# A change to a kernel

A Trainium2 kernel in raw Bass. Each change is traced through the code before it is run; then its result is given, and at the end why.

## The inputs

From the reference program:

~~~python
kernel_name = 'mk_audio_tower_d1_tok_audfeat256_r4_fd2af5'
~~~

The reference program's inputs, by name, type and shape:

~~~text
x: float32 [32, 750, 64]
L0_tok_w: float32 [5, 1, 64]
L0_tok_b: float32 [64]
L0_tok_gamma: float32 [64]
L0_tok_beta: float32 [64]
L0_tok_alpha: float32 [64]
L0_attn_f_in_w: float32 [256, 64]
L0_attn_f_conv_w: float32 [128, 4]
L0_attn_f_conv_b: float32 [128]
L0_attn_f_xproj_w: float32 [48, 128]
L0_attn_f_dt_w: float32 [128, 16]
L0_attn_f_dt_b: float32 [128]
L0_attn_f_A_log: float32 [128, 16]
L0_attn_f_D: float32 [128]
L0_attn_f_out_w: float32 [64, 128]
L0_attn_b_in_w: float32 [256, 64]
L0_attn_b_conv_w: float32 [128, 4]
L0_attn_b_conv_b: float32 [128]
L0_attn_b_xproj_w: float32 [48, 128]
L0_attn_b_dt_w: float32 [128, 16]
L0_attn_b_dt_b: float32 [128]
L0_attn_b_A_log: float32 [128, 16]
L0_attn_b_D: float32 [128]
L0_attn_b_out_w: float32 [64, 128]
L0_ffn_gate_w: float32 [64, 8]
L0_ffn_gate_b: float32 [8]
L0_ffn_W1: float32 [8, 64, 128]
L0_ffn_b1: float32 [8, 128]
L0_ffn_W2: float32 [8, 128, 64]
L0_ffn_b2: float32 [8, 64]
~~~

## The kernel

This version passes the check below. Parts that the changes do not touch are left out, as marked.

~~~python
from contextlib import ExitStack
import concourse.bass as bass
from concourse import mybir
ALU = mybir.AluOpType
ACT = mybir.ActivationFunctionType
AX = mybir.AxisListType
F32 = mybir.dt.float32
P = 128
CLIPS, TOKENS, CH = 32, 375, 64
PAIRS = CLIPS // 2
TAPS = 5
DIN, NSTATE, RANK, CTAPS = 128, 16, 16, 4
ND, NN = 32, 4
DG, NG = DIN // ND, NSTATE // NN
UNITS = 4
STEPS = UNITS * DG
EXPERTS, HID = 8, 128
AHEAD = 2
LOG_MARGIN = 2.0 ** -23
CHUNKS, CT = 3, 125
COLS = {}
for _name, _n in (("tok_w", TAPS), ("tok_b", 1), ("gamma", 1), ("beta", 1), ("alpha", 1), ("conv_b", 2), ("dt_b", 2),
                  ("D", 2), ("a_log", 2 * DG * NG), ("b1", EXPERTS), ("eps_clip", 1), ("eps_ln", 1), ("one", 1)):
    COLS[_name] = (sum(n for _, n in COLS.values()), _n)
NCOLS = sum(n for _, n in COLS.values())
def wait(eng, semaphore, count):
    if not isinstance(count, int) or count > 0:
        eng.wait_ge(semaphore, count)
def load_constants(nc, ctx, d):
    shapes = {
        "cols": [P, NCOLS], "ident": [P, P], "center": [P, P], "average": [P, P],
# ... lines 32 to 35 left out
def token_phase(nc, c, h, w, d):
    with ExitStack() as ctx:
# ... lines 38 to 56 left out
        ps_conv = ctx.enter_context(nc.psum_tensor("ps_conv", [P, 2, 512], F32))
        ps_stat = ctx.enter_context(nc.psum_tensor("ps_stat", [P, 2, 512], F32))
        ps_wdt = ctx.enter_context(nc.psum_tensor("ps_wdt", [P, 2, 512], F32))
# ... lines 60 to 78 left out
        def col(name, k=0, rows=P):
            at = COLS[name][0] + k
            return c["cols"][0][0:rows, at:at + 1]
        block = ctx.enter_context(nc.Block())
        @block.sync
        def _(sp):
            for name in ("cols", "ident"):
# ... lines 86 to 90 left out
            with sp.Fori(0, PAIRS // 2) as i:
# ... lines 92 to 94 left out
        def _(act):
            for name in ("center", "average"):
# ... lines 97 to 103 left out
            act.preload_act_table_set("natural_log_exp_and_others")
            act.sem_inc(slot_free, 2)
            act.wait_ge(consts_in, 64)
            with act.Fori(0, PAIRS // 2) as i:
                for k in range(2):
                    act.wait_ge(x_free, 2 * i + k + 3)
                    act.activation(h[:, 2 * i + k, :], ps_conv[:, k, 0:TOKENS], ACT.Identity,
                                   bias=col("tok_b")).then_inc(slot_free, 1)
            act.wait_ge(weights_in, 144)
            act.activation(w["decay"][:, 0, :], col2(c, "a_log"), ACT.Exp).then_inc(act_weights, 1)
            act.activation(c["wo"][0][:], c["wo"][0][:], ACT.Copy, scale=0.5).then_inc(act_weights, 1)
            act.wait_ge(wdt_ready, 1)
            act.activation(w["wdt"][:], ps_wdt[:, :, 0:DIN], ACT.Copy).then_inc(act_weights, 1)
            act.wait_ge(var_ready, 1)
            act.activation(lnv[:], ps_stat[:, 1, 0:PAIRS], ACT.Ln, bias=col("eps_clip")).then_inc(rstd_steps, 1)
# ... lines 119 to 122 left out
        def _(pe):
            pe.wait_ge(taps_made, TAPS)
            with pe.Fori(0, PAIRS // 2) as i:
                for k in range(2):
                    pe.wait_ge(x_in[k], 16 * i + 16)
                    pe.wait_ge(slot_free, 2 * i + k + 1)
                    for t, (parity, at) in enumerate(((1, 0), (0, 1), (1, 1), (0, 2), (1, 2))):
                        mm = pe.matmul(ps_conv[:, k, 0:TOKENS], tap[:, t, :], x[:, k, parity, at:at + TOKENS],
                                       start=(t == 0), stop=(t == TAPS - 1))
                    mm.then_inc(x_free, 1)
            pe.wait_ge(weights_in, 144)
            for r in range(2):
                mm = pe.matmul(ps_wdt[:, r, 0:DIN], xdt[:, r, :], dtw[:, r, :], start=True, stop=True)
            mm.then_inc(wdt_ready, 1)
# ... lines 137 to 143 left out
        def _(v):
            v.memset(x[:, :, :, 0:TOKENS + 2:TOKENS + 1], 0.0).then_inc(x_free, 2)
            v.wait_ge(consts_in, 64)
            for t in range(TAPS):
                v.tensor_scalar(tap[:, t, :], c["ident"][0][:], col("tok_w", t), None, ALU.mult).then_inc(taps_made, 1)
            with v.Fori(0, PAIRS) as i:
# ... lines 150 to 164 left out
            v.tensor_scalar(scale[:], scale[:], col("gamma"), None, ALU.mult).then_inc(dve, 1)
# ... lines 166 to 168 left out
            v.tensor_scalar(shift[:], shift[:], col("beta"), None, ALU.add).then_inc(dve, 1)
            v.wait_ge(dve, 7)
            with v.Fori(0, PAIRS // 2) as i:
                for k in range(2):
# ... lines 173 to 177 left out
                    v.tensor_scalar(neg[:, k, :], tile, 0.0, col("alpha"), ALU.min, ALU.mult).then_inc(neg_made, 1)
# ... lines 179 to 182 left out
        def _(g):
# ... lines 184 to 188 left out
            for r in range(2):
                g.tensor_scalar(w["skip"][:, r, :], c["ident"][0][:], col("D", r), None, ALU.mult).then_inc(pool_weights, 1)
# ... lines 191 to 193 left out
def col2(c, name):
    at, n = COLS[name]
    return c["cols"][0][:, at:at + n]
def stage_jobs(s, has_next, has_before):
    jobs = []
    if has_next:
        jobs += {0: ["cen"], 1: ["var"], 3: ["x0", "z0"], 4: ["x1", "z1"], 5: ["x2", "z2"], 6: ["x3", "z3"],
                 7: ["dt0", "dt1"], 8: ["dt2", "dt3"], 9: ["bc0"], 10: ["bc1"], 11: ["bc2"], 12: ["bc3"]}.get(s, [])
    if s == 2 and has_before:
# ... lines 203 to 206 left out
def pair_jobs(has_next, has_before):
    return [j for s in range(STEPS) for j in stage_jobs(s, has_next, has_before)]
PROLOGUE = [j for j in pair_jobs(True, False) if j != "out0"]
N_PRO, N_FIRST, N_MID = len(PROLOGUE), len(pair_jobs(True, False)), len(pair_jobs(True, True))
class Jobs:
    def __init__(self, names, base, parity):
        self.names, self.base, self.parity = names, base, parity
    def number(self, job):
        return self.base + self.names.index(job)
    def bank(self, job):
        return (self.parity + self.names.index(job)) % 2
def jobs_of(pair, has_next, has_before):
    assert N_MID % 2 == 0
    if not has_before:
        return Jobs(pair_jobs(has_next, False), N_PRO, N_PRO % 2)
    return Jobs(pair_jobs(has_next, True), N_PRO + N_FIRST + N_MID * (pair - 1), (N_PRO + N_FIRST) % 2)
# ... lines 223 to 225 left out
def mamba_phase(nc, c, h, w, bc_dram, dl_dram):
    with ExitStack() as ctx:
        def sb(name, shape, dt=F32):
            return ctx.enter_context(nc.sbuf_tensor(name, shape, dt))
        def ps(name, shape):
            return ctx.enter_context(nc.psum_tensor(name, shape, F32))
        def sem(name):
            return ctx.enter_context(nc.semaphore("m_" + name))
        T = TOKENS
        PAD = CTAPS - 1
# ... lines 236 to 238 left out
        un = sb("un", [P, T + 2 * PAD])
# ... lines 240 to 254 left out
        ps_du = ps("ps_du", [P, 2, 512])
        ps_y = ps("ps_y", [P, 512])
        ps_job = ps("ps_job", [P, 2, 512])
        ps_b = ps("ps_b", [P, 3 * 512])
# ... lines 259 to 284 left out
        def const(name):
            return c[name][0]
        def col(name, k=0):
            at = COLS[name][0] + k
            return c["cols"][0][:, at:at + 1]
        def decay_col(r, g, n):
            at = r * DG * NG + g * NG + n
            return w["decay"][:, 1, at:at + 1]
# ... lines 293 to 296 left out
        def run_pairs(prologue, pair_body, tail, engine):
            prologue()
            pair_body(0, 0, jobs_of(0, True, False), True, False)
            with engine.Fori(0, (PAIRS - 2) // 2) as i:
                for k in range(2):
                    q = 2 * i + 1 + k
                    pair_body(q, (1 + k) % 2, jobs_of(q, True, True), True, True)
            q = PAIRS - 1
            pair_body(q, q % 2, jobs_of(q, False, True), False, True)
            tail()
# ... lines 307 to 309 left out
        def _(sp):
            def stack(q):
                sp.wait_ge(un_ready, q + 1)
                for b in range(2):
                    rows = un[CH * b:CH * b + CH]
                    sp.dma_start(two[0:CH, b, :], rows).then_inc(two_in, 16)
                    sp.dma_start(two[CH:P, b, 0:T + 2 * PAD - 2], rows[:, 2:]).then_inc(two_in, 16)
# ... lines 317 to 324 left out
            def read_delta(q, k, u):
                if u == 0:
                    sp.wait_ge(dl_out, 16 * (q + 1))
                wait(sp, decay_ready, DG * (UNITS * q + u - 1))
# ... lines 329 to 332 left out
            def read_states(q, k, u, first, buf, arrived, used):
                if u == 0:
                    sp.wait_ge(bc_out, 16 * (q + 1))
                wait(sp, used, DG * (UNITS * q + u - 1))
# ... lines 337 to 343 left out
            def prologue():
                numbers["of"] = PROLOGUE_JOBS
                stack(0)
                write(0, 0)
                for read in (read_delta, read_b, read_c):
                    read(0, 0, 0)
            def pair_body(q, k, jobs, has_next, has_before):
                numbers["of"] = jobs
                read_delta(q, k, 1)
                read_b(q, k, 1)
                if has_next:
                    stack(q + 1)
                read_c(q, k, 1)
                for u in (2, 3):
                    for read in (read_delta, read_b, read_c):
                        read(q, k, u)
                if has_next:
                    write(q + 1, 1 - k)
                    for read in (read_delta, read_b, read_c):
                        read(q + 1, 1 - k, 0)
            run_pairs(prologue, pair_body, lambda: None, sp)
        @block.tensor
        def _(pe):
            def project(jobs, name, q, kq):
# ... lines 368 to 378 left out
                wait(pe, job_taken, jobs.number(name) - 1)
                out = ps_job[:, jobs.bank(name), 0:T]
                if name == "cen":
                    products = [(const("center")[:], h[:, q, :])]
                elif name == "var":
                    products = [(const("average")[:], sq[:])]
                elif kind == "x":
                    starts = (0, 1) if r == 0 else (PAD + 1, PAD)
                    products = [(w["wk"][:, r, i, :], two[:, b, at:at + T]) for i, at in enumerate(starts)]
                elif kind == "z":
                    products = [(const("wz")[:, r, :], two[:, b, PAD:PAD + T])]
                elif kind == "dt":
                    products = [(w["wdt"][:, r, :], xs[:, kq, u, :])]
                elif kind == "bc":
                    out = out[0:2 * NSTATE]
                    products = [(const("wbc")[:, r, :], xs[:, kq, u, :])]
                else:
                    products = [(const("wo")[:, r, b, :], yz[:, r, :]) for r in range(2)]
                for i, (weight, moving) in enumerate(products):
                    mm = pe.matmul(out, weight, moving, start=(i == 0), stop=(i == len(products) - 1))
                mm.then_inc(job_ready, 1)
            def replicate_du(step, q, k, s):
                u, g = divmod(s, DG)
                pe.wait_ge(du_ready, q + 1)
                wait(pe, drive_ready, step - 1)
                pe.matmul(ps_du[:, s % 2, 0:T], const("sel_d")[:, g, :], du[:, k, u, :], start=True,
                          stop=True).then_inc(du_rep, 1)
            def sum_states(step, unit, k, s):
                u, g = divmod(s, DG)
                if g == 1:
                    wait(pe, gated, unit)
# ... lines 410 to 412 left out
                for n in range(NG):
                    for back in (1, 0):
                        rows = slice(ND * (g - back), ND * (g - back) + ND)
                        mm = pe.matmul(ps_y[rows, 0:T], const("sum_n")[:], st[:, (s - back) % 4, n, :], start=False,
                                       stop=(n == NG - 1), skip_group_check=True)
                mm.then_inc(summed, 2)
            def prologue():
                pe.wait_ge(zeroed, 1)
                for name in PROLOGUE:
                    project(PROLOGUE_JOBS, name, 0, 0)
                replicate_du(0, 0, 0, 0)
            def pair_body(q, k, jobs, has_next, has_before):
                for s in range(STEPS):
                    step = STEPS * q + s
                    if s + 1 < STEPS:
                        replicate_du(step + 1, q, k, s + 1)
                    elif has_next:
                        replicate_du(step + 1, q + 1, 1 - k, 0)
                    for name in stage_jobs(s, has_next, has_before):
                        if name == "out1":
                            project(jobs, name, q - 1, None)
                        elif name == "out0":
                            project(jobs, name, q, None)
                        else:
                            project(jobs, name, q + 1, 1 - k)
                    if s > 1 and s % 2 == 1:
                        sum_states(step - 2, UNITS * q + (s - 2) // DG, k, s - 2)
                    elif s == 1 and has_before:
                        sum_states(step - 2, UNITS * q - 1, 1 - k, STEPS - 1)
# ... lines 442 to 445 left out
            run_pairs(prologue, pair_body, tail, pe)
        @block.scalar
        def _(act):
            def take(jobs, name, out, func=ACT.Copy, bias=None):
                act.wait_ge(job_ready, jobs.number(name) + 1)
                bank = ps_job[0:out.shape[0], jobs.bank(name), 0:T]
                if bias is None:
                    act.activation(out, bank, func).then_inc(job_taken, 1)
                else:
                    act.activation(out, bank, func, bias=bias).then_inc(job_taken, 1)
            def do_job(jobs, name, q, k):
# ... lines 457 to 461 left out
                elif name == "var":
                    take(jobs, name, sq[:], ACT.Ln, col("eps_ln"))
                    act.wait_ge(job_taken, jobs.number(name) + 1)
                    act.activation(rstd[:], sq[:], ACT.Exp, scale=-0.5).then_inc(rstd_ready, 1)
                elif kind == "x":
                    take(jobs, name, xs[:, k, u, :], ACT.Identity, col("conv_b", u % 2))
                elif kind == "z":
                    if u == 0:
                        wait(act, gated, UNITS * (q - 1))
                    take(jobs, name, sz[:, k, u, :])
                elif kind == "dt":
                    take(jobs, name, pre[:, u, :], ACT.Identity, col("dt_b", u % 2))
                elif kind == "bc":
                    if u == 0:
                        wait(act, bc_out, 16 * q)
                    take(jobs, name, bc[:, u, :])
                elif kind == "out":
                    wait(act, added, 2 * q + u - 1)
                    take(jobs, name, res[:, u, :])
            def silus(jobs, k):
                act.preload_act_table_set("silu_and_others")
# ... lines 483 to 485 left out
                act.preload_act_table_set("natural_log_exp_and_others")
            def softplus_steps(jobs, q, k):
# ... lines 488 to 493 left out
                wait(act, dl_out, 16 * q)
                act.activation(dl[:], tmp[:], ACT.Ln, bias=col("one")).then_inc(softplus, 1)
            def decays(step, q, s):
# ... lines 497 to 499 left out
                wait(act, state_ready, step - 3)
# ... lines 501 to 504 left out
            def prologue():
                act.preload_act_table_set("natural_log_exp_and_others")
                for name in PROLOGUE:
                    do_job(PROLOGUE_JOBS, name, 0, 0)
                    if name == "z3":
                        silus(PROLOGUE_JOBS, 0)
                    if name == "dt3":
                        softplus_steps(PROLOGUE_JOBS, 0, 0)
                act.wait_ge(zeroed, 1)
                for s in range(AHEAD):
                    decays(s, 0, s)
            def pair_body(q, k, jobs, has_next, has_before):
                for s in range(STEPS):
                    step = STEPS * q + s
                    if s + AHEAD < STEPS:
                        decays(step + AHEAD, q, s + AHEAD)
                    elif has_next:
                        decays(step + AHEAD, q + 1, s + AHEAD - STEPS)
                    for name in stage_jobs(s, has_next, has_before):
                        if name == "out1":
                            do_job(jobs, name, q - 1, None)
                        elif name == "out0":
                            do_job(jobs, name, q, None)
                        else:
                            do_job(jobs, name, q + 1, 1 - k)
                    if has_next and s == 6:
                        silus(jobs, 1 - k)
                    if has_next and s == 8:
                        softplus_steps(jobs, q + 1, 1 - k)
            def tail():
                do_job(TAIL_JOBS, "out1", PAIRS - 1, None)
            run_pairs(prologue, pair_body, tail, act)
        @block.vector
        def _(v):
            def normalize(q):
                v.wait_ge(rstd_ready, q + 1)
                wait(v, two_in, 64 * q)
                v.tensor_tensor(un[:, PAD:PAD + T], cen[:], rstd[:], ALU.mult).then_inc(un_ready, 1)
# ... lines 543 to 551 left out
            def scan(step, q, s):
# ... lines 553 to 557 left out
                wait(v, state_ready, step)
# ... lines 559 to 564 left out
                wait(v, summed, step - 3)
# ... lines 566 to 573 left out
            def prologue():
                v.memset(dec[:, :, 0:NG * T + 1:T], 0.0)
                v.memset(un[:, 0:PAD], 0.0)
                v.memset(un[:, PAD + T:], 0.0).then_inc(zeroed, 1)
                v.wait_ge(zeroed, 1)
                normalize(0)
                delta(0, 0)
            def pair_body(q, k, jobs, has_next, has_before):
                for s in range(STEPS):
                    step = STEPS * q + s
                    u = s // DG
                    scan(step, q, s)
                    if s % DG == 1:
                        if u > 0:
                            read = {1: "out1" if has_before else None, 3: "out0"}.get(u)
                            gate(UNITS * q + u - 1, k, u - 1, None if read is None else jobs.number(read) + 1)
                        elif has_before:
                            gate(UNITS * q - 1, 1 - k, UNITS - 1, None)
                    if has_next and s == 1:
                        normalize(q + 1)
                    if has_next and s == 11:
                        delta(q + 1, 1 - k)
# ... lines 596 to 598 left out
            run_pairs(prologue, pair_body, tail, v)
        @block.gpsimd
        def _(g):
# ... lines 602 to 612 left out
            def prologue():
                drive_input(0, 0)
            def pair_body(q, k, jobs, has_next, has_before):
                for s in range(STEPS):
                    b = {3: 1 if has_before else None, 12: 0}.get(s)
                    if b is not None:
                        g.wait_ge(job_taken, jobs.number(f"out{b}") + 1)
                    weight_states(STEPS * q + s, q, s)
                    if b is not None:
                        add(q - b, b)
                    if has_next and s == 11:
                        drive_input(q + 1, 1 - k)
            def tail():
                g.wait_ge(job_taken, TAIL_JOBS.base + 1)
                add(PAIRS - 1, 1)
                g.wait_ge(added, 2 * PAIRS)
            run_pairs(prologue, pair_body, tail, g)
def expert_phase(nc, c, h, d, out):
    with ExitStack() as ctx:
        def sb(name, shape):
            return ctx.enter_context(nc.sbuf_tensor(name, shape, F32))
        def ps(name, shape):
            return ctx.enter_context(nc.psum_tensor(name, shape, F32))
        def sem(name):
            return ctx.enter_context(nc.semaphore("e_" + name))
        T, E, R = TOKENS, EXPERTS, 2 * CHUNKS
        w1 = sb("w1", [P, 2, E, HID])
        w2 = sb("w2", [HID, E, CH])
        b2 = sb("b2", [R * E, R * CH])
        gate_w = sb("gate_w", [P, 2, E])
        gate_b = sb("gate_b", [P, R, E])
        rank = sb("rank", [P, R, E])
        cen = sb("cen2", [P, T])
        sq = sb("sq2", [P, T])
        rstd = sb("rstd2", [P, T])
        un = sb("un2", [P, 2, T])
        hc = sb("hc", [P, T])
        act_h = sb("act_h", [P, 2, E, T])
        lg = sb("lg", [CT, R, E])
        pr = sb("pr", [CT, R, E])
        hit = sb("hit", [CT, R, E])
        one1 = sb("one1", [CT, R, E])
        one2 = sb("one2", [CT, R, E])
        mx = sb("mx", [CT, R])
        cw = sb("cw", [CT, 2, R, E])
        cwt = sb("cwt", [R * E, CT])
# ... lines 659 to 669 stand in the diff
        sq_ready = sem("sq_ready")
        var_ready = sem("var_ready")
        var_taken = sem("var_taken")
        rstd_ready = sem("rstd_ready")
        un_ready = sem("un_ready")
        logits_ready = sem("logits_ready")
        shifted = sem("shifted")
        exps_ready = sem("exps_ready")
        dve = sem("dve")
        cw_ready = sem("cw_ready")
        cwt_ready = sem("cwt_ready")
        cwt_taken = sem("cwt_taken")
        hc_ready = sem("hc_ready")
        base_ready = sem("base_ready")
        base_taken = sem("base_taken")
        hid_ready = sem("hid_ready")
        hid_taken = sem("hid_taken")
        out_ready = sem("out_ready")
        out_taken = sem("out_taken")
        reduced = sem("reduced")
        finished = sem("finished")
        stored = [sem("stored0"), sem("stored1")]
        def const(name):
            return c[name][0]
        def col(name, k=0):
# ... lines 695 to 708 stand in the diff
        @block.sync
        def _(sp):
            for t, name in loads:
# ... lines 712 to 718 stand in the diff
                sp.wait_ge(finished, q + 1)
                for b in range(2):
                    sp.dma_start(out[2 * q + b].rearrange("(p c) n -> p c n", c=CHUNKS),
                                 tok[:, k, CHUNKS * b:CHUNKS * b + CHUNKS, :]).then_inc(stored[k], 16)
            run_pairs(prologue, pair_body, lambda: store(PAIRS - 1, (PAIRS - 1) % 2), sp)
            for k in range(2):
                sp.wait_ge(stored[k], 16 * 2 * (PAIRS // 2))
        @block.tensor
# ... lines 727 to 732 stand in the diff
                pe.wait_ge(cen_taken, q + 1)
# ... lines 734 to 750 stand in the diff
                pe.matmul(ps_t[0:CT, 0:R * CH], cwt[:], b2[:], start=True, stop=False, skip_group_check=True)
                rows = ps_t[0:CT, 0:R * CH].rearrange("p (b c n) -> p b c n", b=2, c=CHUNKS)
                for ch in range(CHUNKS):
                    mm = pe.matmul(rows[:, :, ch, :], hc[:, ch:T:CHUNKS], const("ident")[:], start=False,
                                   stop=(ch == CHUNKS - 1), skip_group_check=True)
# ... lines 756 to 763 stand in the diff
                wait(pe, out_taken, n - 1)
                for e in range(E):
                    mm = pe.matmul(ps_e[0:CT, (b * CHUNKS + ch) % 2, e * CH:e * CH + CH], act_h[:, b, e, ch:T:CHUNKS],
                                   w2[:, e, :], start=True, stop=True)
                mm.then_inc(out_ready, 1)
            def prologue():
                pe.wait_ge(loaded, 16 * len(loads))
# ... lines 771 to 795 stand in the diff
            run_pairs(prologue, pair_body, tail, pe)
        @block.scalar
        def _(act):
            def squares(q):
                act.wait_ge(cen_ready, q + 1)
                wait(act, un_ready, q)
                act.activation(cen[:], ps_n[:, 0:T], ACT.Copy).then_inc(cen_taken, 1)
                act.wait_ge(cen_taken, q + 1)
                wait(act, rstd_ready, q)
                act.activation(sq[:], cen[:], ACT.Square).then_inc(sq_ready, 1)
            def inverse_deviation(q):
                act.wait_ge(var_ready, q + 1)
                act.activation(sq[:], ps_n[:, 0:T], ACT.Ln, bias=col("eps_ln")).then_inc(var_taken, 1)
                act.wait_ge(var_taken, q + 1)
                act.activation(rstd[:], sq[:], ACT.Exp, scale=-0.5).then_inc(rstd_ready, 1)
# ... lines 811 to 820 stand in the diff
                   .then_inc(base_taken, 1)
            def gelu(q, b, e):
                n = (2 * q + b) * E + e
# ... lines 824 to 861 stand in the diff
            def normalize(q, k):
                v.wait_ge(rstd_ready, q + 1)
                wait(v, hid_ready, 2 * E * (q - 1))
                v.tensor_tensor(un[:, k, :], cen[:], rstd[:], ALU.mult).then_inc(un_ready, 1)
            def wide(t):
                return t[:].unsqueeze(2).to_broadcast([CT, R, E])
            class Chain:
                def __init__(self, q):
                    self.count = GATE_STEPS * q
                def then(self, ins):
                    ins.then_inc(dve, 1)
                    self.count = self.count + 1
                    v.wait_ge(dve, self.count)
            def shift_logits(q):
# ... lines 876 to 882 stand in the diff
                return ch
            def choose(q, k, ch):
                v.wait_ge(exps_ready, q + 1)
                ch.then(v.tensor_reduce(mx[:], pr[:], AX.X, ALU.add))
                ch.then(v.reciprocal(mx[:], mx[:]))
                ch.then(v.tensor_tensor(pr[:], pr[:], wide(mx), ALU.mult))
                ch.then(v.tensor_reduce(mx[:], pr[:], AX.X, ALU.max))
                ch.then(v.tensor_tensor(hit[:], pr[:], wide(mx), ALU.is_equal))
                ch.then(v.tensor_tensor(hit[:], hit[:], rank[0:CT], ALU.mult))
                ch.then(v.tensor_reduce(mx[:], hit[:], AX.X, ALU.max))
                ch.then(v.tensor_tensor(one1[:], hit[:], wide(mx), ALU.is_equal))
                ch.then(v.scalar_tensor_tensor(one2[:], one1[:], -2.0, pr[:], ALU.mult, ALU.add))
                ch.then(v.tensor_reduce(mx[:], one2[:], AX.X, ALU.max))
                ch.then(v.tensor_tensor(hit[:], one2[:], wide(mx), ALU.is_equal))
                ch.then(v.tensor_tensor(hit[:], hit[:], rank[0:CT], ALU.mult))
                ch.then(v.tensor_reduce(mx[:], hit[:], AX.X, ALU.max))
                ch.then(v.tensor_tensor(one2[:], hit[:], wide(mx), ALU.is_equal))
                ch.then(v.tensor_tensor(one1[:], one1[:], one2[:], ALU.add))
                v.tensor_tensor(cw[:, k], pr[:], one1[:], ALU.mult).then_inc(cw_ready, 1)
            def take_chunk(q, k, b, ch):
                n = (2 * q + b) * CHUNKS + ch
                row = b * CHUNKS + ch
                v.wait_ge(out_ready, n + 1)
                v.tensor_tensor(prod[:, row % 2], ps_e[0:CT, row % 2, :].rearrange("p (e n) -> p e n", e=E),
                                cw[:, k, row, :].unsqueeze(2).to_broadcast([CT, E, CH]), ALU.mult).then_inc(out_taken, 1)
                v.wait_ge(out_taken, n + 1)
                v.tensor_reduce(red[:, k, row, :], prod[:, row % 2].rearrange("p e n -> p n e"), AX.X, ALU.add)\
                 .then_inc(reduced, 1)
            def finish(q, k):
                v.wait_ge(reduced, R * (q + 1))
                v.wait_ge(base_taken, q + 1)
                v.tensor_tensor(tok[:, k], tok[:, k], red[:, k], ALU.add).then_inc(finished, 1)
            def prologue():
# ... lines 916 to 936 stand in the diff
                finish(PAIRS - 1, (PAIRS - 1) % 2)
            run_pairs(prologue, pair_body, tail, v)
        @block.gpsimd
        def _(g):
# ... lines 941 to 947 stand in the diff
        h = ctx.enter_context(nc.sbuf_tensor("h", [P, PAIRS, TOKENS], F32))
        with ExitStack() as own:
            w = {n: own.enter_context(nc.sbuf_tensor("w_" + n, s, dt)) for n, s, dt in (
                ("decay", [P, 2, 2 * DG * NG], F32), ("wk", [P, 2, 2, DIN], F32), ("skip", [P, 2, P], F32),
                ("wdt", [P, 2, DIN], F32))}
            token_phase(nc, c, h, w, d)
            mamba_phase(nc, c, h, w, scratch[0], scratch[1])
        expert_phase(nc, c, h, d, out)
def layouts(np, i):
    f = np.float32
    both = lambda a: np.concatenate([a, a], axis=0)
    arrays = {"x": i["x"].reshape(PAIRS, 2, TOKENS, 2, CH).transpose(0, 1, 4, 3, 2).reshape(PAIRS, P, 2, TOKENS)}
    cols = np.zeros((P, NCOLS), f)
    def put(name, value, k=0):
        value = np.asarray(value)
        value = value.reshape(P, -1)
        at = COLS[name][0] + k
        cols[:, at:at + value.shape[1]] = value
    put("tok_w", both(i["L0_tok_w"].reshape(TAPS, CH).T))
    for name, key in (("tok_b", "L0_tok_b"), ("gamma", "L0_tok_gamma"), ("beta", "L0_tok_beta"), ("alpha", "L0_tok_alpha")):
        put(name, both(i[key]))
    put("b1", i["L0_ffn_b1"].T)
    put("eps_clip", np.full(P, 1e-3, f))
    put("eps_ln", np.full(P, 1e-5, f))
    put("one", np.ones(P, f))
    wx, wz = np.zeros((P, 2, DIN), f), np.zeros((P, 2, DIN), f)
    wo = np.zeros((DIN, 2, 2, P), f)
    wbc, conv_rep = np.zeros((DIN, 2, 2 * NSTATE), f), np.zeros((P, 2, 2, DIN), f)
    xdt, dtw = np.zeros((RANK, 2, DIN), f), np.zeros((RANK, 2, DIN), f)
    for r, n in enumerate("fb"):
        g = lambda name: i[f"L0_attn_{n}_{name}"]
        put("conv_b", g("conv_b"), r)
        put("dt_b", g("dt_b"), r)
        put("D", g("D"), r)
        a = g("A_log").reshape(DG, ND, NG, NN).transpose(3, 1, 0, 2).reshape(P, DG * NG)
        put("a_log", a, r * DG * NG)
        for b in range(2):
            rows = slice(CH * b, CH * b + CH)
            wx[rows, r] = g("in_w")[0:DIN].T
# ... lines 987 to 989 left out
        wz[0:CH, r] = g("in_w")[DIN:2 * DIN].T
# ... lines 991 to 993 left out
    w1, gate_w = np.zeros((P, 2, EXPERTS, HID), f), np.zeros((P, 2, EXPERTS), f)
    rows_of = 2 * CHUNKS
    b2 = np.zeros((rows_of, EXPERTS, rows_of, CH), f)
    for b in range(2):
        rows = slice(CH * b, CH * b + CH)
        w1[rows, b] = i["L0_ffn_W1"].transpose(1, 0, 2)
        gate_w[rows, b] = i["L0_ffn_gate_w"]
    for n in range(rows_of):
        b2[n, :, n] = i["L0_ffn_b2"]
    channel = np.arange(P) // CH
    same = (channel[:, None] == channel[None, :]).astype(f) / f(CH)
# ... lines 1005 to 1011 left out
    arrays.update(
        cols=cols, ident=np.eye(P, dtype=f), center=np.eye(P, dtype=f) - same, average=same, sel_d=sel_d, sum_n=sum_n,
        wz=wz, wbc=wbc, wo=wo, wx=wx, conv_rep=conv_rep, xdt=xdt, dtw=dtw, w1=w1,
        w2=i["L0_ffn_W2"].transpose(1, 0, 2), b2=b2.reshape(rows_of * EXPERTS, rows_of * CH), gate_w=gate_w,
        gate_b=np.broadcast_to(i["L0_ffn_gate_b"], (P, rows_of, EXPERTS)),
        rank=np.broadcast_to(np.arange(EXPERTS, 0, -1).astype(f), (P, rows_of, EXPERTS)))
    return {n: np.ascontiguousarray(a) for n, a in arrays.items()}
def kernel(**inputs):
# ... lines 1020 to 1025 left out
    out = nc.dram_tensor("out", (CLIPS, TOKENS, CH), F32, kind="ExternalOutput").ap()
# ... lines 1027 to 1031 left out
~~~

## The check

Each version is built for the chip and then run in the instruction-level simulator with its race detector on. The run must end, and the outputs must be finite and agree with the reference within bounds. A version can fail by a data race, a semaphore race, a deadlock, NaN or inf, wrong values, a read of memory that it has not written, or a refusal by the build. The simulator fills memory that was never written with NaN and refuses most reads of bytes that still belong to an earlier tile.

## Change 1, to the kernel above

~~~diff
--- before.py
+++ after.py
@@ -659,11 +659,12 @@
         prod = sb("prod", [CT, 2, E, CH])
         red = sb("red", [CT, 2, R, CH])
         tok = sb("tok", [CT, 2, R, CH])
-        ps_h = ps("ps_h", [P, 2, 512])
+        ps_h = ps("ps_h", [P, 4, 512])
         ps_e = ps("ps_e", [P, 2, 512])
         ps_t = ps("ps_t", [P, 512])
         ps_n = ps("ps_n", [P, 512])
-        ps_g = ps("ps_g", [P, 512])
+        ps_logits = ps_t[0:CT, R * CH:R * CH + R * E]
+        ps_cwt = ps_n[0:R * E, T:T + CT]
         loaded = sem("loaded")
         cen_ready = sem("cen_ready")
         cen_taken = sem("cen_taken")
@@ -695,14 +696,17 @@
             at = COLS[name][0] + k
             return c["cols"][0][:, at:at + 1]
         GATE_STEPS = 17
-        AFTER = {2: 0, 5: 1, 7: 2}
+        AFTER = ({1: (0,), 4: (1,), 6: (2,)}, {2: (0,1,2)})
         def run_pairs(prologue, pair_body, tail, engine):
+            def body(q, k, turn, ahead=2, has_before=True):
+                pair_body(q, k, ahead > 0, ahead > 1, has_before, turn)
             prologue()
-            pair_body(0, 0, True, False, 0)
-            with engine.Fori(0, (PAIRS - 2) // 2) as i:
+            body(0, 0, 0, has_before=False)
+            with engine.Fori(0, (PAIRS - 4) // 2) as i:
                 for k in range(2):
-                    pair_body(2 * i + 1 + k, (1 + k) % 2, True, True, i + 1)
-            pair_body(PAIRS - 1, (PAIRS - 1) % 2, False, True, PAIRS // 2)
+                    body(2 * i + 1 + k, (1 + k) % 2, i + 1)
+            for q in range(PAIRS - 3, PAIRS):
+                body(q, q % 2, (q + 1) // 2, PAIRS - 1 - q)
             tail()
         block = ctx.enter_context(nc.Block())
         loads = [(w1, "w1"), (w2, "w2"), (b2, "b2"), (gate_w, "gate_w"), (gate_b, "gate_b"), (rank, "rank")]
@@ -712,7 +716,7 @@
                 sp.dma_start(t[:], d[name]).then_inc(loaded, 16)
             def prologue():
                 pass
-            def pair_body(q, k, has_next, has_before, turn):
+            def pair_body(q, k, has_next, has_two, has_before, turn):
                 if has_before:
                     store(q - 1, 1 - k)
             def store(q, k):
@@ -727,6 +731,7 @@
         def _(pe):
             def center(q):
                 wait(pe, cen_taken, q)
+                wait(pe, cwt_taken, q - 1)
                 pe.matmul(ps_n[:, 0:T], const("center")[:], h[:, q, :], start=True, stop=True).then_inc(cen_ready, 1)
             def variance(q):
                 pe.wait_ge(sq_ready, q + 1)
@@ -734,17 +739,19 @@
                 pe.matmul(ps_n[:, 0:T], const("average")[:], sq[:], start=True, stop=True).then_inc(var_ready, 1)
             def logits(q, k):
                 pe.wait_ge(un_ready, q + 1)
-                wait(pe, cwt_taken, q)
+                wait(pe, shifted, q)
+                wait(pe, base_taken, q)
                 for b in range(2):
                     for ch in range(CHUNKS):
                         at = (b * CHUNKS + ch) * E
-                        mm = pe.matmul(ps_g[0:CT, at:at + E], un[:, k, ch:T:CHUNKS], gate_w[:, b, :], start=True, stop=True)
+                        mm = pe.matmul(ps_logits[:, at:at + E], un[:, k, ch:T:CHUNKS], gate_w[:, b, :], start=True, stop=True)
                 mm.then_inc(logits_ready, 1)
             def turn_weights(q, k):
                 pe.wait_ge(cw_ready, q + 1)
-                pe.matmul(ps_g[0:R * E, 0:CT], cw[:, k].rearrange("p a b -> p (a b)"), const("ident")[0:CT, 0:CT],
+                pe.matmul(ps_cwt, cw[:, k].rearrange("p a b -> p (a b)"), const("ident")[0:CT, 0:CT],
                           start=True, stop=True).then_inc(cwt_ready, 1)
-            def base(q):
+            def base(q, with_next):
+                pe.wait_ge(shifted, q + 1 + with_next)
                 pe.wait_ge(cwt_taken, q + 1)
                 pe.wait_ge(hc_ready, q + 1)
                 wait(pe, base_taken, q)
@@ -756,8 +763,8 @@
                 mm.then_inc(base_ready, 1)
             def hidden(q, k, b, e):
                 n = (2 * q + b) * E + e
-                wait(pe, hid_taken, n - 1)
-                pe.matmul(ps_h[:, e % 2, 0:T], w1[:, b, e, :], un[:, k, :], start=True, stop=True).then_inc(hid_ready, 1)
+                wait(pe, hid_taken, n - 3)
+                pe.matmul(ps_h[:, e % 4, 0:T], w1[:, b, e, :], un[:, k, :], start=True, stop=True).then_inc(hid_ready, 1)
             def experts_out(q, b, ch):
                 n = (2 * q + b) * CHUNKS + ch
                 pe.wait_ge(hid_taken, (2 * q + b) * E + E)
@@ -771,25 +778,25 @@
                 center(0)
                 variance(0)
                 logits(0, 0)
-                turn_weights(0, 0)
-                base(0)
-            def pair_body(q, k, has_next, has_before, turn):
+                center(1)
+                variance(1)
+            def pair_body(q, k, has_next, has_two, has_before, turn):
                 for b in range(2):
                     for e in range(E):
                         hidden(q, k, b, e)
-                        if e in AFTER and (b or has_before):
-                            experts_out(q if b else q - 1, 1 - b, AFTER[e])
-                        if has_next:
-                            if (b, e) == (0, 0):
-                                center(q + 1)
-                            if (b, e) == (0, 2):
-                                variance(q + 1)
-                            if (b, e) == (0, 6):
-                                logits(q + 1, 1 - k)
-                            if (b, e) == (1, 5):
-                                turn_weights(q + 1, 1 - k)
-                            if (b, e) == (1, 7):
-                                base(q + 1)
+                        if b or has_before:
+                            for ch in AFTER[b].get(e, ()):
+                                experts_out(q if b else q - 1, 1 - b, ch)
+                        if has_next and (b, e) == (0, 2):
+                            logits(q + 1, 1 - k)
+                        if has_two and (b, e) == (0, 4):
+                            center(q + 2)
+                        if has_two and (b, e) == (0, 6):
+                            variance(q + 2)
+                        if (b, e) == (0, 2):
+                            turn_weights(q, k)
+                        if (b, e) == (0, 7):
+                            base(q, has_next)
             def tail():
                 for ch in range(CHUNKS):
                     experts_out(PAIRS - 1, 1, ch)
@@ -811,10 +818,17 @@
             def exps(q):
                 act.wait_ge(shifted, q + 1)
                 act.activation(pr[:], lg[:], ACT.Exp).then_inc(exps_ready, 1)
+            def natural_window(q, with_exps=True, with_deviation=True):
+                act.preload_act_table_set("natural_log_exp_and_others")
+                if with_deviation:
+                    inverse_deviation(q + 1)
+                if with_exps:
+                    exps(q)
+                act.preload_act_table_set("gelu_and_others")
             def take_cwt(q):
                 act.wait_ge(cwt_ready, q + 1)
                 wait(act, base_ready, q)
-                act.activation(cwt[:], ps_g[0:R * E, 0:CT], ACT.Copy).then_inc(cwt_taken, 1)
+                act.activation(cwt[:], ps_cwt, ACT.Copy).then_inc(cwt_taken, 1)
             def take_base(q, k):
                 act.wait_ge(base_ready, q + 1)
                 act.activation(tok[:, k].rearrange("p a b -> p (a b)"), ps_t[0:CT, 0:R * CH], ACT.Copy)\
@@ -824,38 +838,26 @@
                 act.wait_ge(hid_ready, n + 1)
                 if e == 0:
                     wait(act, out_ready, (2 * q + b - 1) * CHUNKS)
-                act.activation(act_h[:, b, e, :], ps_h[:, e % 2, 0:T], ACT.Gelu, bias=col("b1", e)).then_inc(hid_taken, 1)
-            def natural():
+                act.activation(act_h[:, b, e, :], ps_h[:, e % 4, 0:T], ACT.Gelu, bias=col("b1", e)).then_inc(hid_taken, 1)
+            def prologue():
                 act.preload_act_table_set("natural_log_exp_and_others")
-            def prologue():
-                natural()
                 squares(0)
                 inverse_deviation(0)
-                exps(0)
-                take_cwt(0)
-                take_base(0, 0)
-                act.preload_act_table_set("gelu_and_others")
-            def pair_body(q, k, has_next, has_before, turn):
+                squares(1)
+                natural_window(0)
+            def pair_body(q, k, has_next, has_two, has_before, turn):
                 for b in range(2):
                     for e in range(E):
                         gelu(q, b, e)
-                        if has_next:
-                            if (b, e) == (0, 0):
-                                squares(q + 1)
-                            if (b, e) == (0, 2):
-                                natural()
-                                inverse_deviation(q + 1)
-                                act.preload_act_table_set("gelu_and_others")
-                            if (b, e) == (1, 0):
-                                natural()
-                                exps(q + 1)
-                                act.preload_act_table_set("gelu_and_others")
-                            if (b, e) == (1, 5):
-                                take_cwt(q + 1)
-                            if (b, e) == (1, 7):
-                                if has_before:
-                                    act.wait_ge(stored[1 - k], 2 * 16 * turn)
-                                take_base(q + 1, 1 - k)
+                        if has_two and (b, e) == (0, 4):
+                            squares(q + 2)
+                        if has_next and (b, e) == (1, 0):
+                            natural_window(q + 1, with_deviation=has_two)
+                        if (b, e) == (0, 2):
+                            take_cwt(q)
+                        if (b, e) == (0, 7):
+                            wait(act, stored[k], 2 * 16 * (turn - k))
+                            take_base(q, k)
             run_pairs(prologue, pair_body, lambda: None, act)
         @block.vector
         def _(v):
@@ -876,7 +878,7 @@
                 v.wait_ge(logits_ready, q + 1)
                 wait(v, exps_ready, q)
                 ch = Chain(q)
-                ch.then(v.tensor_tensor(lg[:], ps_g[0:CT, 0:R * E].rearrange("p (a b) -> p a b", a=R), gate_b[0:CT],
+                ch.then(v.tensor_tensor(lg[:], ps_logits.rearrange("p (a b) -> p a b", a=R), gate_b[0:CT],
                                         ALU.add))
                 ch.then(v.tensor_reduce(mx[:], lg[:], AX.X, ALU.max))
                 v.tensor_tensor(lg[:], lg[:], wide(mx), ALU.subtract).then_inc(shifted, 1)
@@ -916,21 +918,21 @@
                 v.wait_ge(loaded, 16 * len(loads))
                 normalize(0, 0)
                 choose(0, 0, shift_logits(0))
-            def pair_body(q, k, has_next, has_before, turn):
+            def pair_body(q, k, has_next, has_two, has_before, turn):
                 chain = None
                 for b in range(2):
                     for e in range(E):
-                        if e in AFTER and (b or has_before):
-                            take_chunk(q if b else q - 1, k if b else 1 - k, 1 - b, AFTER[e])
+                        if b or has_before:
+                            for ch in AFTER[b].get(e, ()):
+                                take_chunk(q if b else q - 1, k if b else 1 - k, 1 - b, ch)
                         if has_before and (b, e) == (0, 7):
                             finish(q - 1, 1 - k)
-                        if has_next:
-                            if (b, e) == (0, 3):
-                                normalize(q + 1, 1 - k)
-                            if (b, e) == (1, 0):
-                                chain = shift_logits(q + 1)
-                            if (b, e) == (1, 3):
-                                choose(q + 1, 1 - k, chain)
+                        if has_next and (b, e) == (0, 0):
+                            normalize(q + 1, 1 - k)
+                        if has_next and (b, e) == (0, 4):
+                            chain = shift_logits(q + 1)
+                        if has_next and (b, e) == (1, 3):
+                            choose(q + 1, 1 - k, chain)
             def tail():
                 for ch in range(CHUNKS):
                     take_chunk(PAIRS - 1, (PAIRS - 1) % 2, 1, ch)
@@ -941,7 +943,7 @@
             def copy_h(q):
                 wait(g, base_ready, q)
                 g.tensor_copy(hc[:], h[:, q, :]).then_inc(hc_ready, 1)
-            run_pairs(lambda: copy_h(0), lambda q, k, n, b, t: copy_h(q + 1) if n else None, lambda: None, g)
+            run_pairs(lambda: copy_h(0), lambda q, k, n, n2, b, t: copy_h(q + 1) if n else None, lambda: None, g)
 def build(nc, d, out, scratch):
     with ExitStack() as ctx:
         c = load_constants(nc, ctx, d)
~~~

### Trace

1. The diff, hunk by hunk.
 - PSUM: `ps_h` grows from 2 to 4 banks. `ps_g` goes. `ps_logits` becomes columns 384 to 432 of `ps_t` (rows 0:125), and `ps_cwt` becomes rows 0:48, columns 375:500 of `ps_n`.
 - `AFTER` becomes a pair of dicts of tuples. `run_pairs` gains `has_two`, loops over q = 1..12, and peels q = 13, 14, 15.
 - SP: the signature only.
 - PE waits: `center` waits `cwt_taken`; `logits` waits `shifted` and `base_taken`, no longer `cwt_taken`; `base` waits `shifted`; `hidden` rotates over 4 banks.
 - PE order: the prologue runs `center(1)` and `variance(1)` in place of `turn_weights(0, 0)` and `base(0)`. `logits(q + 1)`, `turn_weights(q)` and `base(q)` move within the pair.
 - ACT: adds `natural_window`; `take_cwt` reads `ps_cwt`; `gelu` uses `e % 4`; prologue and pair order change.
 - DVE: reads `ps_logits`; `normalize` and `shift_logits` move earlier; chunks follow the new `AFTER`.
 - Pool: the lambda takes six arguments.

2. Does PSUM fit? 4 + 2 + 1 + 1 = 8 banks of 2 KiB, which is exactly what the Trainium skill gives per partition. `ps_logits` ends at 432 and `ps_cwt` at 500, both below 512. The slices are plain access patterns, and `rows` in `base` already is a rearranged slice of `ps_t`. Engines touching them are PE, ACT and DVE, all allowed in PSUM. The space question closes.

3. Does `run_pairs` cover each pair once? q = 0; then i = 0..5 gives q = 1..12; then 13, 14, 15. `ahead` is 2, 1, 0 for the last three, so `center(q + 2)` last runs at q = 13 for pair 15. The buffer index `(1 + k) % 2` is 1 at q = 1 and 0 at q = 2. Pool's lambda receives `(q, k, has_next, has_two, has_before, turn)`, six values. This closes.

4. ACT's wait on `stored[k]`, at `wait(act, stored[k], 2 * 16 * (turn - k))`. At q = 1, turn is 1 and k is 1, so the count is 0. At q = 2 it is 32, the two stores of q = 0. At q = 13 turn is 7 and k is 1, so it is 192, the stores of q = 1, 3, ..., 11. At q = 14 it is 224, the stores of q = 0, 2, ..., 12. The counts match.

5. The prologue by hand.
 - PE runs `center(0)`, `variance(0)`, then `logits(0, 0)`, whose waits `wait(pe, shifted, 0)` and `wait(pe, base_taken, 0)` are skipped because the count is 0. It waits `un_ready` 1.
 - Does `center(1)` overwrite `ps_n` under ACT's read of the variance? `un_ready` 1 comes from `normalize(0, 0)`, which waits `rstd_ready` 1, and `inverse_deviation` waits `var_taken` before the activation that increments it. The read is complete.
 - `cen_ready` reaches 2. `squares(1)` waits it and `un_ready` 1, so the old `cen` and `rstd` have been read. `cen_taken` reaches 2 and `sq_ready` 2; `variance(1)` then runs and `var_ready` reaches 2.
 - `natural_window(0)` calls `inverse_deviation(1)` (`rstd_ready` 2) and `exps(0)`, which waits `shifted` 1. DVE's `shift_logits(0)` supplies that. `choose(0, ...)` brings `cw_ready` to 1.
 - At the end `base_taken`, `base_ready`, `cwt_ready` and `cwt_taken` are all 0, since no prologue now calls `base`, `turn_weights`, `take_cwt` or `take_base`.

6. The first pair body on PE, q = 0, k = 0. `hidden` for e = 0, 1, 2 has n = 0, 1, 2 and `wait(pe, hid_taken, n - 3)` skips. Banks 0, 1, 2 are distinct. `b or has_before` is false, so no experts run. At (0, 2), `if has_next and (b, e) == (0, 2): logits(q + 1, 1 - k)` calls `logits(1, 1)`.
 `pe.wait_ge(un_ready, 2)`: DVE's `normalize(1, 1)` stands at (0, 0) and waits `rstd_ready` 2, which step 5 gave; `hid_ready` count is 0. It passes.
 `wait(pe, shifted, 1)`: met by `shift_logits(0)`.
 `wait(pe, base_taken, 1)`: who brings `base_taken` to 1?

7. Following `base_taken`. Its increment is the activation in `take_base`, `.then_inc(base_taken, 1)`; `finish`, `base` and `logits` only wait on it. `take_base(0, 0)` is called by ACT at (0, 7) and starts with `act.wait_ge(base_ready, 1)`. `base_ready` is incremented by `mm.then_inc(base_ready, 1)` in `base`, called on PE as `if (b, e) == (0, 7): base(q, has_next)`. That is five `hidden` positions after `logits(1, 1)` in PE's own stream. PE is held at the wait in `logits(1, 1)`, so `base(0, True)` is never reached.

8. Could the wait have an off-by-one reading that saves it? The parameter inside `logits` is the pair being computed, so the call with `q + 1` = 1 asks for count 1, meaning `take_base(0)` is done. `wait` only skips when the count is an integer not above 0, and 1 is above. The removed prologue called `base(0)` and `take_base(0, 0)` before the first body, which would have given the 1; the new one does not. Conversely `base(0, True)` waits `shifted >= 0 + 1 + 1` = 2, which needs `logits(1)` first. So `logits(1)` needs `base(0)` and `base(0)` needs `logits(1)`; either order on PE would be circular.

9. The other engines at that point. ACT runs `gelu(0, 0, 0..2)`, then `take_cwt(0)` waits `cwt_ready` 1, which comes from `turn_weights(0, 0)`, placed after `logits(1, 1)` on PE. DVE's `shift_logits(1)` at (0, 4) waits `logits_ready` 2. SP's body at q = 0 stores nothing, and at q = 1 waits `finished` 1. Pool's `copy_h(1)` has count 1 on `base_ready` only through `wait(g, base_ready, 1)`, so it also stops. Every engine is stopped and nothing outside increments these semaphores.

10. Does anything fail earlier? The prologue accesses to `ps_n`, `cen`, `sq` and `rstd` are ordered by the counts of step 5. In `ps_t`, PE writes logits of pair 0 and DVE reads them after `logits_ready` 1; PE's next work is in `ps_n` and `ps_h`. ACT's GELU of bank e waits `hid_ready` n + 1, and PE's next bank is another one. `pr` is written by `exps(0)` after `shifted` 1, and `choose` waits `exps_ready` 1. No race, unwritten read or illegal operand shows before the stop.

11. Later places, briefly. `center(q + 2)` waits `cwt_taken` q + 1, and `turn_weights(q)` stands before it in the stream, so that one would order. These are never reached.

12. Weighing: the one fault found holds on every schedule, because it is a cycle through PE's program order and the semaphore `base_taken`, with no dependence on timing. It is met in the first body of the expert phase. The forecast is a hang, with PE stopped in `logits(1, 1)`.

Verdict before the run: it deadlocks (chance of passing: 3 in 100).

### Result

The version deadlocked.

~~~text
DeadlockException: Deadlock detected!
simulate(): machine quiescent with 44 timeline(s) still parked — deadlock:
  core 0 I-3701: parked on SemWait { wait: SyncWait { sync_type: semaphore, id: 164, ant_name: Some("e_base_taken"), wait_mode: sem_ge_imm, wait_value: Some(1), wait_reg: None }, receive_overhead_ns: 29 }
  core 0 I-4542: parked on SemWait { wait: SyncWait { sync_type: semaphore, id: 160, ant_name: Some("e_cwt_ready"), wait_mode: sem_ge_imm, wait_value: Some(1), wait_reg: None }, receive_overhead_ns: 8 }
[cut]
~~~

## Trying a fix

Steps 6 to 8 found it: I-3701, at `e_base_taken` 1, fits PE's wait in `logits(1, 1)`; I-4542, at `e_cwt_ready` 1, fits step 9's `take_cwt(0)`. The rest is cut. `logits(q)` must wait only for `take_base(q - 2)`, count `q - 1`.

~~~diff
--- before.py
+++ after.py
@@ -741,5 +741,5 @@
                 pe.wait_ge(un_ready, q + 1)
                 wait(pe, shifted, q)
-                wait(pe, base_taken, q)
+                wait(pe, base_taken, q - 1)
                 for b in range(2):
                     for ch in range(CHUNKS):
~~~

`logits(1)` now skips the wait, and `logits(q + 1)` asks for count q, supplied by `take_base(q - 1)` one body earlier. `ps_t` stays ordered: `base(q)` still waits for `shifted` of pair q + 1, and the next logits wait for `take_base(q)`. The following waits, for `cwt_taken`, `hc_ready`, `stored` and `var_ready`, trace through to pair 15. The remaining risk is a race that the early stop hid, in the shared bank `ps_n` or in left-out lines. Chance of passing: 88 in 100.

The patched version passed the check.

The run confirms that the one changed count cures the deadlock, with `shifted`, `cwt_taken` and `stored` as the change left them; the patched version was not run on a chip. It adds no order and gives up no part of the change. The try's "must wait only for `take_base(q - 2)`" holds of `base_taken` alone: `logits` also waits for `un_ready` and `shifted`.

## Why change 1 failed

The rule that decides, from the code's program order and semaphores: a wait cannot be met by work that its own engine has queued behind it, nor by another engine's work that needs that work. Before the change, `logits` wrote to `ps_g`, a bank that it shared only with `turn_weights`, and had no wait on `base_taken`, and the prologue ran `base(0)` and `take_base(0, 0)`. A chip would hang too (not run on a chip).

The trace in hindsight. The forecast was right, by the right cause. Step 7 decided it, by following `base_taken` back to `base(0, True)`, five `hidden` positions behind the wait in PE's stream; step 8 ruled out a skip. Recounted, the `stored[k]` counts of step 4 and the column ends of step 2 hold. The pass of the patched version shows no fault, caught by the check, in the bank sharing and store counts of steps 2 to 5 and 11. Step 2's fit also needs the left-out lines of `load_constants` to hold no PSUM; that the version was built and ran bears this out.

To carry over. When prologue work moves into a software-pipelined body and a shared bank gains a new wait, trace the first trip: check that nothing which the awaited count needs stands behind the wait on the waiting engine's own stream, and that the pair index in the wait fits the call's `q + 1`.
